# Relative-position scores computed two chunks at a time, with the key-order skew split into its own step and the attention step schedule and PSUM drains rebalanced

A Trainium2 kernel in Tile, reviewed for correctness before it was run.

## The reference

~~~python
import numpy as np
import jax
import jax.numpy as jnp
def _softmax(x, axis=-1):
    return jax.nn.softmax(x, axis=axis)
def _gelu(x):
    return jax.nn.gelu(x, approximate=True)
def _silu(x):
    return jax.nn.silu(x)
def _sigmoid(x):
    return jax.nn.sigmoid(x)
def _layernorm(x, axis=-1, eps=1e-05):
    m = jnp.mean(x, axis=axis, keepdims=True)
    v = jnp.var(x, axis=axis, keepdims=True)
    return (x - m) / jnp.sqrt(v + eps)
def _scatter_add(tgt, idx, src, axis=0):
    return tgt.at[idx].add(src)
def _segment_sum(src, seg, n):
    return jax.ops.segment_sum(src, seg, n)
kernel_name = 'mk_recurrent_d1_jaxref_r4_b70172'
def setup_inputs(seed: int=0):
    np.random.seed(seed)
    _w = jnp.asarray
    def _L0_attn_setup():
        import jax, jax.numpy as jnp
        import numpy as np
        NUM_HEADS = 16
        key = jax.random.key(seed)
        ks = jax.random.split(key, 11)
        B, S, D = (4, 256, 256)
        M = 128
        hd = D // NUM_HEADS
        s = 0.02
        return {'x': jax.random.normal(ks[0], (B, S, D), jnp.float32), 'Wq': jax.random.normal(ks[1], (D, D), jnp.float32) * s, 'bq': jax.random.normal(ks[2], (D,), jnp.float32) * s, 'Wk': jax.random.normal(ks[3], (D, D), jnp.float32) * s, 'bk': jax.random.normal(ks[4], (D,), jnp.float32) * s, 'Wv': jax.random.normal(ks[5], (D, D), jnp.float32) * s, 'bv': jax.random.normal(ks[6], (D,), jnp.float32) * s, 'Wo': jax.random.normal(ks[7], (D, D), jnp.float32) * s, 'bo': jax.random.normal(ks[8], (D,), jnp.float32) * s, 'rel_k': jax.random.normal(ks[9], (2 * M + 1, hd), jnp.float32), 'rel_v': jax.random.normal(ks[10], (2 * M + 1, hd), jnp.float32)}
    _L0_attn_in = _L0_attn_setup()
    def _L0_ffn_setup():
        import jax, jax.numpy as jnp
        import numpy as np
        D = 256
        H = 1024
        E = 8
        B, N = (2, 512)
        key = jax.random.key(seed)
        ks = jax.random.split(key, 5)
        x = jax.random.normal(ks[0], (B, N, D), dtype=jnp.float32)
        W1 = jax.random.normal(ks[1], (E, D, H), dtype=jnp.float32) / np.sqrt(D)
        W2 = jax.random.normal(ks[2], (E, H, D), dtype=jnp.float32) / np.sqrt(H)
        Wg = jax.random.normal(ks[3], (D, E), dtype=jnp.float32) / np.sqrt(D)
        bg = jax.random.normal(ks[4], (E,), dtype=jnp.float32) * 0.01
        return {'x': x, 'W1': W1, 'W2': W2, 'Wg': Wg, 'bg': bg}
    _L0_ffn_in = _L0_ffn_setup()
    _d = {'L0_attn_x': _L0_attn_in['x'], 'L0_attn_Wq': _L0_attn_in['Wq'], 'L0_attn_bq': _L0_attn_in['bq'], 'L0_attn_Wk': _L0_attn_in['Wk'], 'L0_attn_bk': _L0_attn_in['bk'], 'L0_attn_Wv': _L0_attn_in['Wv'], 'L0_attn_bv': _L0_attn_in['bv'], 'L0_attn_Wo': _L0_attn_in['Wo'], 'L0_attn_bo': _L0_attn_in['bo'], 'L0_attn_rel_k': _L0_attn_in['rel_k'], 'L0_attn_rel_v': _L0_attn_in['rel_v'], 'L0_ffn_W1': _L0_ffn_in['W1'], 'L0_ffn_W2': _L0_ffn_in['W2'], 'L0_ffn_Wg': _L0_ffn_in['Wg'], 'L0_ffn_bg': _L0_ffn_in['bg']}
    _x0 = _d['L0_attn_x']
    _d['L0_attn_x'] = jax.random.normal(jax.random.fold_in(jax.random.key(seed), 1), (2, 2048, 256), dtype=_x0.dtype)
    del _x0
    return _d
def reference(L0_attn_x, L0_attn_Wq, L0_attn_bq, L0_attn_Wk, L0_attn_bk, L0_attn_Wv, L0_attn_bv, L0_attn_Wo, L0_attn_bo, L0_attn_rel_k, L0_attn_rel_v, L0_ffn_W1, L0_ffn_W2, L0_ffn_Wg, L0_ffn_bg):
    def _L0_attn_ref(x, Wq, bq, Wk, bk, Wv, bv, Wo, bo, rel_k, rel_v):
        import jax, jax.numpy as jnp
        import numpy as np
        NUM_HEADS = 16
        B, S, D = x.shape
        H = NUM_HEADS
        hd = D // H
        M = (rel_k.shape[0] - 1) // 2
        def proj(W, b):
            return (x @ W.T + b).reshape(B, S, H, hd).transpose(0, 2, 1, 3)
        q = proj(Wq, bq)
        k = proj(Wk, bk)
        v = proj(Wv, bv)
        r = jnp.arange(S)
        idx = jnp.clip(r[None, :] - r[:, None], -M, M) + M
        rpk = rel_k[idx]
        rpv = rel_v[idx]
        content = jnp.einsum('bhqd,bhkd->bhqk', q, k)
        relative = jnp.einsum('bhqd,qkd->bhqk', q, rpk)
        scores = (content + relative) / jnp.sqrt(jnp.float32(hd))
        w = jax.nn.softmax(scores, axis=-1)
        out = jnp.einsum('bhqk,bhkd->bhqd', w, v) + jnp.einsum('bhqk,qkd->bhqd', w, rpv)
        out = out.transpose(0, 2, 1, 3).reshape(B, S, D)
        return out @ Wo.T + bo
    def _L0_ffn_ref(x, W1, W2, Wg, bg):
        import jax, jax.numpy as jnp
        import numpy as np
        D = 256
        H = 1024
        E = 8
        B, N = (2, 512)
        b, n, d = x.shape
        e = Wg.shape[1]
        xf = x.reshape(b * n, d)
        logits = xf @ Wg + bg
        one_hot = jax.nn.one_hot(jnp.argmax(logits, axis=-1), e, dtype=x.dtype)
        h = jax.nn.gelu(jnp.einsum('td,edh->eth', xf, W1), approximate=True)
        y = jnp.einsum('eth,ehd->etd', h, W2)
        out = jnp.einsum('etd,te->td', y, one_hot)
        return out.reshape(b, n, d)
    x = L0_attn_x
    xn = _layernorm(x, axis=-1)
    s = _L0_attn_ref(xn, L0_attn_Wq, L0_attn_bq, L0_attn_Wk, L0_attn_bk, L0_attn_Wv, L0_attn_bv, L0_attn_Wo, L0_attn_bo, L0_attn_rel_k, L0_attn_rel_v)
    g = _silu(_L0_ffn_ref(xn, L0_ffn_W1, L0_ffn_W2, L0_ffn_Wg, L0_ffn_bg))
    x = x + s * g
    return x
_drawn_inputs = setup_inputs
def setup_inputs(seed=0):
    import zlib
    import numpy as np
    out = dict(_drawn_inputs(seed))
    spreads = {}
    factors = {'L0_attn_Wq': 4.998,
     'L0_attn_bq': 8.0,
     'L0_attn_Wk': 8.0,
     'L0_attn_bk': 64.0,
     'L0_attn_Wv': 8.0,
     'L0_attn_bv': 25.07,
     'L0_attn_bo': 7.984,
     'L0_attn_rel_k': 4.4,
     'L0_ffn_bg': 7.518}
    for name, (base, spread) in spreads.items():
        noise = np.random.default_rng([zlib.crc32(name.encode()), seed]).standard_normal(out[name].shape)
        drawn = base * np.exp(spread * noise) if base else spread * noise
        out[name] = jnp.asarray(drawn.astype(out[name].dtype))
    for name, factor in factors.items():
        out[name] = (out[name] * factor).astype(out[name].dtype)
    return out
~~~

## The kernel before

This version passed the check below.

Parts that the change does not touch are left out, as marked.

~~~python
from contextlib import ExitStack
import concourse.bass as bass
import concourse.tile as tile
from concourse import mybir
from concourse._compat import with_exitstack
from concourse.masks import make_identity
F32 = mybir.dt.float32
I32 = mybir.dt.int32
AF = mybir.ActivationFunctionType
ALU = mybir.AluOpType
AX = mybir.AxisListType
PSUM = bass.MemoryType.PSUM
DRAM = bass.MemoryType.DRAM
P = 128
HEADS = 16
HD = 16
HG = 4
NG = HEADS // HG
ONE = 30
RIGHT = 31
SUM = 16
MASS = 17
VW = MASS + 1
LOW = -3.0e38
GREATEST = 1e20
EPS = 1e-5
TB = 512
TE = 256
# ... lines 29 to 52 left out
):
    nc = tc.nc
    B, S, D = x.shape
    T = B * S
    E, _, H = w1.shape
    ND, NH, NT = D // P, H // P, T // P
    NC, NQ = S // P, S // TB
    CB = TB // P
    xf = x.flatten_outer_dims()
    of = out.flatten_outer_dims()
    const = ctx.enter_context(tc.tile_pool(name="const", bufs=1))
    dram = ctx.enter_context(tc.tile_pool(name="dram", bufs=1, space=DRAM))
    ident = const.tile([P, P], F32, name="ident")
    make_identity(nc, ident)
    eps_t = const.tile([P, 1], F32, name="eps_t")
    nc.vector.memset(eps_t, EPS)
    wg_t = const.tile([P, ND, E], F32, name="wg_t")
    nc.sync.dma_start(out=wg_t, in_=wg.rearrange("(k p) e -> p k e", p=P))
    bg_t = const.tile([P, E], F32, name="bg_t")
    nc.sync.dma_start(out=bg_t, in_=bg.partition_broadcast(P))
    rank = const.tile([P, E], F32, name="rank")
    for e in range(E):
        nc.vector.memset(rank[:, e : e + 1], float(E - e))
    def load(name, shape, src):
        t = const.tile(shape, F32, name=name)
# ... lines 78 to 87 left out
    NE = T // TE + E - 1
    AE = TE // P
    gate_d = dram.tile([P, NT * D], F32, name="gate_d")
    xs_d = dram.tile([NE * TE, D], F32, name="xs_d")
    ys_d = dram.tile([NE * TE, D], F32, name="ys_d")
    q_d = dram.tile([D, T], F32, name="q_d")
    qx_d = dram.tile([2 * HEADS, T], F32, name="qx_d")
    k_d = dram.tile([D, T], F32, name="k_d")
    v_d = dram.tile([B * NG * P, NC * HG * VW], F32, name="v_d")
    slot = const.tile([P, NT], I32, name="slot")
    expert = const.tile([P, NE], I32, name="expert")
    with (
        tc.tile_pool(name="ln", bufs=6) as lnp,
        tc.tile_pool(name="ln1", bufs=1) as ln1,
        tc.tile_pool(name="proj", bufs=2) as prp,
        tc.tile_pool(name="lnps", bufs=3, space=PSUM) as lnps,
        tc.tile_pool(name="lgps", bufs=1, space=PSUM) as lgps,
        tc.tile_pool(name="pps", bufs=4, space=PSUM) as pps,
    ):
        xnT = ln1.tile([P, ND, T], F32, name="xnT")
        xn = ln1.tile([P, NT, D], F32, name="xn")
        plog = lgps.tile([P, NT, E], F32, name="plog")
        for i in range(T // TB):
            xt = lnp.tile([P, CB, D], F32, name="xt")
# ... lines 112 to 114 left out
            st = lnp.tile([P, CB, 6], F32, name="st")
            mv = lnp.tile([P, CB, 2], F32, name="mv")
# ... lines 117 to 119 left out
            sd = lnp.tile([P, CB], F32, name="sd")
            nc.scalar.activation(sd, mv[:, :, 1], AF.Sqrt, bias=eps_t)
            rs = lnp.tile([P, CB], F32, name="rs")
# ... lines 123 to 132 left out
            for k in range(ND):
                ps = lnps.tile([P, CB, P], F32, name="tps")
# ... lines 135 to 149 left out
        zrow = ln1.tile([P, 2, D], F32, name="zrow")
# ... lines 151 to 155 left out
        lg = ln1.tile([P, NT, E], F32, name="lg")
# ... lines 157 to 159 left out
        top = ln1.tile([P, NT, 1], F32, name="top")
        nc.vector.tensor_reduce(top, lg, AX.X, ALU.max)
        key = ln1.tile([P, NT, E], F32, name="key")
# ... lines 163 to 166 left out
        top2 = ln1.tile([P, NT, 1], F32, name="top2")
        nc.vector.tensor_reduce(top2, key, AX.X, ALU.max)
        onehot = ln1.tile([P, NT, E], F32, name="onehot")
        nc.vector.tensor_tensor(onehot, key, top2.to_broadcast([P, NT, E]), ALU.is_equal)
        before = ln1.tile([P, P], F32, name="before")
# ... lines 172 to 176 left out
        ones = ln1.tile([P, P], F32, name="ones")
        nc.gpsimd.memset(ones, 1.0)
        flat = onehot.rearrange("p t e -> p (t e)")
        pr = lnps.tile([P, NT, E], F32, name="tps")
        nc.tensor.matmul(pr.rearrange("p t e -> p (t e)"), lhsT=before, rhs=flat, start=True, stop=True)
        pt = lnps.tile([P, NT, E], F32, name="tps")
        nc.tensor.matmul(pt.rearrange("p t e -> p (t e)"), lhsT=ones, rhs=flat, start=True, stop=True)
        tot = ln1.tile([P, NT, E], F32, name="tot")
# ... lines 185 to 187 left out
        while step < NT:
            nxt = ln1.tile([P, NT, E], F32, name=f"run{step}")
# ... lines 190 to 192 left out
        ni = ln1.tile([P, E], I32, name="ni")
# ... lines 194 to 196 left out
        ends = ln1.tile([P, E], F32, name="ends")
        nc.vector.tensor_copy(ends, ni)
        first = ln1.tile([P, E], F32, name="first")
# ... lines 200 to 205 left out
        at = ln1.tile([P, NT, E], F32, name="at")
# ... lines 207 to 210 left out
        slotf = ln1.tile([P, NT, 1], F32, name="slotf")
        nc.vector.tensor_reduce(slotf, at, AX.X, ALU.add)
        nc.vector.tensor_copy(slot, slotf[:, :, 0])
        begin = ln1.tile([P, NE], F32, name="begin")
# ... lines 215 to 218 left out
        over = ln1.tile([P, NE, E], F32, name="over")
# ... lines 220 to 225 left out
        expf = ln1.tile([P, NE, 1], F32, name="expf")
# ... lines 227 to 244 left out
        right = ln1.tile([P, HEADS], F32, name="right")
# ... lines 246 to 250 left out
        for a in range(ND):
            r = ln1.tile([P, HEADS], F32, name=f"right{a}")
# ... lines 253 to 261 left out
        zq = ln1.tile([HEADS, TB], F32, name="zq")
# ... lines 263 to 265 left out
        for n in range(2):
            vt = ln1.tile([P, CB, HEADS, VW], F32, name=f"vt{n}")
            nc.gpsimd.memset(vt, 1.0)
            vts.append(vt)
        for i in range(T // TB):
            cols = slice(i * TB, (i + 1) * TB)
            def project(w, a, bias, scale, dst, name):
                ps = pps.tile([P, TB], F32, name="pp")
# ... lines 274 to 281 left out
                t = prp.tile([P, TB], F32, name=name)
# ... lines 283 to 286 left out
            ps = pps.tile([HEADS, TB], F32, name="pp")
            for a in range(ND):
                nc.tensor.matmul(ps, lhsT=rights[a], rhs=qs[a], start=(a == 0), stop=(a == ND - 1))
            rt = prp.tile([HEADS, TB], F32, name="rt")
# ... lines 291 to 296 left out
            for half in range(2):
                ps = pps.tile([P, 2, HEADS, HD], F32, name="pp")
# ... lines 299 to 315 left out
            for g in range(NG):
                G = b * NG + g
# ... lines 318 to 329 left out
    vdiff = const.tile([P, 1], F32, name="vdiff")
    nc.vector.tensor_tensor(vdiff, rvc[:, 1:2], rvc[:, 0:1], ALU.subtract)
    with (
        tc.tile_pool(name="setup", bufs=1) as sup,
        tc.tile_pool(name="setupps", bufs=2, space=PSUM) as supps,
    ):
        into = sup.tile([P, HG, 32], F32, name="into")
# ... lines 337 to 341 left out
        for g in range(NG):
            ps = supps.tile([P, D], F32, name="so")
# ... lines 344 to 347 left out
    rel0 = const.tile([P, 1], F32, name="rel0")
    nc.vector.tensor_copy(rel0, relk_t[:, 0:1])
    nc.vector.tensor_scalar(relk_t, relk_t, rel0, None, ALU.subtract)
    nc.vector.tensor_tensor(rvd, rvd, rve[:, 0:1, :].to_broadcast([P, 2, HD]), ALU.subtract)
    q_homes, k_homes = [], []
    for n in range(3):
        t = const.tile([P, TB], F32, name=f"q{n}")
        nc.gpsimd.memset(t, 0.0)
        q_homes.append(t)
    for n in range(2):
        t = const.tile([P, S], F32, name=f"kT{n}")
        nc.vector.tensor_copy(t, ones_r.to_broadcast([P, S]))
        k_homes.append(t)
    NCH = B * NG * NC
    NU = NCH // CB
    stat = const.tile([P, NCH, HG, 2], F32, name="stat")
    nc.gpsimd.memset(stat, LOW)
    recs = const.tile([P, NU, CB, HG], F32, name="recs")
    zeros = const.tile([P, HG, P], F32, name="zeros")
    nc.gpsimd.memset(zeros, 0.0)
    mass = const.tile([P, 32], F32, name="mass")
# ... lines 369 to 371 left out
    for n in range(2 * CB):
        z = const.tile([P, HG, 32], F32, name=f"shift{n}")
        nc.gpsimd.memset(z, 0.0)
        shifts.append(z)
    qr_d = []
    for n in range(3):
        z = dram.tile([P, HG * TB], F32, name=f"qr_d{n}")
        nc.sync.dma_start(out=z.rearrange("p (j r) -> p j r", r=TB)[:, :, :P], in_=zeros)
        qr_d.append(z)
    after = mybir.DependencyInfo(mybir.DependencyClass.Sync, mybir.DependencyReason.DATA)
    with (
        tc.tile_pool(name="wexp", bufs=2) as wep,
        tc.tile_pool(name="hid", bufs=2) as hidp,
        tc.tile_pool(name="xps", bufs=2, space=PSUM) as xps,
        tc.tile_pool(name="hps", bufs=4, space=PSUM) as hps,
        tc.tile_pool(name="yps", bufs=2, space=PSUM) as yps,
    ):
        for i in range(NE):
            e = nc.sync.value_load(expert[0:1, i : i + 1], min_val=0, max_val=E - 1)
            w1_t = wep.tile([P, ND, H], F32, name="w1_t")
            nc.sync.dma_start(
                out=w1_t, in_=w1[bass.ds(e, 1), :, :].rearrange("o (k p) h -> p (o k) h", p=P)
            )
            w2_t = wep.tile([P, NH, D], F32, name="w2_t")
            nc.sync.dma_start(
                out=w2_t, in_=w2[bass.ds(e, 1), :, :].rearrange("o (k p) d -> p (o k) d", p=P)
            )
            rows_i = slice(i * TE, (i + 1) * TE)
            xs = hidp.tile([P, AE, D], F32, name="xs")
# ... lines 401 to 403 left out
            for put in scattered:
                tc.add_manual_dep(get, put.name, after, reason="xs_d")
            ps = xps.tile([P, ND, TE], F32, name="xp")
            for k in range(ND):
                for a in range(AE):
                    nc.tensor.transpose(
                        ps[:, k, a * P : (a + 1) * P], xs[:, a, k * P : (k + 1) * P], ident
                    )
            xsT = hidp.tile([P, ND, TE], F32, name="xsT")
            nc.vector.tensor_copy(xsT, ps)
            hT = hidp.tile([P, NH, TE], F32, name="hT")
            for h in range(0, NH, 2):
                ps = hps.tile([P, 2, TE], F32, name="hp")
                for n in range(2):
                    for k in range(ND):
                        nc.tensor.matmul(
                            ps[:, n, :],
                            lhsT=w1_t[:, k, (h + n) * P : (h + n + 1) * P],
# ... lines 422 to 426 left out
            yp = yps.tile([P, AE, D], F32, name="yp")
            for a in range(AE):
                for h in range(NH):
                    nc.tensor.matmul(
                        yp[:, a, :],
                        lhsT=hT[:, h, a * P : (a + 1) * P],
# ... lines 433 to 436 left out
            ys = hidp.tile([P, AE, D], F32, name="ys")
            nc.vector.tensor_copy(ys, yp)
            nc.scalar.dma_start(out=ys_d[rows_i, :].rearrange("(a p) d -> p a d", p=P), in_=ys)
    def chunk(c):
        return slice(c * P, (c + 1) * P)
    def attention(again):
        with ExitStack() as own:
            _attention(own, again)
    def _attention(own, again):
        accp = own.enter_context(tc.tile_pool(name="sacc", bufs=1))
        gop = own.enter_context(tc.tile_pool(name="gout", bufs=2))
        kvp = own.enter_context(tc.tile_pool(name="kv", bufs=2))
        qrp = own.enter_context(tc.tile_pool(name="qr", bufs=1))
        rp = own.enter_context(tc.tile_pool(name="r", bufs=3))
        bandp = own.enter_context(tc.tile_pool(name="band", bufs=2))
        wrtp = own.enter_context(tc.tile_pool(name="wrt", bufs=1))
        smp = own.enter_context(tc.tile_pool(name="small", bufs=2))
        exps = own.enter_context(tc.tile_pool(name="exps", bufs=18))
        finp = own.enter_context(tc.tile_pool(name="fin", bufs=2))
        outp = own.enter_context(tc.tile_pool(name="outp", bufs=1))
        scr = own.enter_context(tc.tile_pool(name="scr", bufs=3, space=DRAM))
        sps = own.enter_context(tc.tile_pool(name="sps", bufs=5, space=PSUM))
        avps = own.enter_context(tc.tile_pool(name="avps", bufs=1, space=PSUM))
        mps = own.enter_context(tc.tile_pool(name="mps", bufs=2, space=PSUM))
        own.enter_context(tc.manual_schedule())
        groups, units, chunks, accs = {}, {}, {}, {}
        def load_q(U):
            G, u = divmod(U, NQ)
            b, g = divmod(G, NG)
            q = q_homes[U % 3]
            t0 = b * S + u * TB
            for j in range(HG):
                h = g * HG + j
                nc.sync.dma_start(
                    out=q[32 * j : 32 * j + HD, :], in_=q_d[h * HD : (h + 1) * HD, t0 : t0 + TB]
                )
                nc.sync.dma_start(
                    out=q[32 * j + ONE : 32 * j + 32, :], in_=qx_d[2 * h : 2 * h + 2, t0 : t0 + TB]
                )
            units[U] = {"G": G, "c0": u * CB, "q": q}
        def load_kv(G):
            b, g = divmod(G, NG)
            kT = k_homes[G % 2]
            for j in range(HG):
                h = g * HG + j
                nc.sync.dma_start(
                    out=kT[32 * j : 32 * j + HD, :],
                    in_=k_d[h * HD : (h + 1) * HD, b * S : (b + 1) * S],
                )
            v = kvp.tile([P, NC, HG, VW], F32, name="v")
            nc.sync.dma_start(out=v.rearrange("p c j x -> p (c j x)"), in_=v_d[G * P : (G + 1) * P, :])
            groups[G] = {"kT": kT, "v": v}
        gates = {}
        def gate(i, stage):
            if stage == 0:
                yt = gates[i] = gop.tile([P, CB * D], F32, name="yt")
                for c in range(CB):
                    t = i * CB + c
                    nc.gpsimd.indirect_dma_start(
                        out=yt[:, c * D : (c + 1) * D],
                        out_offset=None,
                        in_=ys_d,
                        in_offset=bass.IndirectOffsetOnAxis(ap=slot[:, t : t + 1], axis=0),
                    )
                return
            yt = gates.pop(i)
            gt = gop.tile([P, CB * D], F32, name="gt2")
            nc.scalar.activation(gt, yt, AF.Tanh, scale=0.5)
            nc.gpsimd.tensor_scalar(gt, gt, 0.5, 0.5, ALU.mult, ALU.add)
            nc.gpsimd.tensor_tensor(gt, gt, yt, ALU.mult)
            nc.sync.dma_start(out=gate_d[:, i * CB * D : (i + 1) * CB * D], in_=gt)
        def chunk_of(n):
            if n not in chunks:
                un = units[n // CB]
                c = un["c0"] + n % CB
                lo, hi = max(c - 1, 0), min(c + 2, NC)
                far = [(a, True) for a in range(lo)] + [(a, False) for a in range(hi, NC)]
                chunks[n] = {
                    "un": un, "gr": groups[un["G"]], "c": c, "i": n % CB, "lo": lo, "hi": hi,
                    "f0": lo - c + 1, "f1": hi - c + 1, "far": far,
                }
            return chunks[n]
        def off_band(n):
            ch = chunk_of(n)
            q, kT, i = ch["un"]["q"], ch["gr"]["kT"], ch["i"]
            banks = -(-len(ch["far"]) // CB)
            most = smp.tile([P, HG, CB], F32, name="most")
            for s in range(banks):
                keys = ch["far"][s * CB : (s + 1) * CB]
                for j in range(HG):
                    ps = sps.tile([P, TB], F32, name="sp")
                    to = 0
                    for left in (True, False):
                        these = [a for a, side in keys if side == left]
                        if these:
                            rows, w = RIGHT if left else RIGHT + 1, len(these) * P
                            nc.tensor.matmul(
                                ps[:, to : to + w],
                                lhsT=q[32 * j : 32 * j + rows, chunk(i)],
                                rhs=kT[32 * j : 32 * j + rows, these[0] * P : these[0] * P + w],
                                start=True,
                                stop=True,
                            )
                            to += w
                    nc.vector.tensor_reduce(most[:, j, s : s + 1], ps[:, :to], AX.X, ALU.max)
            nc.vector.tensor_reduce(stat[:, n, :, 1:2], most[:, :, :banks], AX.X, ALU.max)
        def rel_scores(n, j):
            ch = chunk_of(n)
            if "qr" not in ch:
                ch["qr"] = qrp.tile([P, HG, 3 * P], F32, name="qr")
                ch["qrs"] = 0
            ps = sps.tile([P, TB], F32, name="sp")
            nc.tensor.matmul(
                ps[:, : 3 * P],
                lhsT=ch["un"]["q"][32 * j : 32 * j + 32, chunk(ch["i"])],
                rhs=relk_t[32 * j : 32 * j + 32, P:],
                start=True,
                stop=True,
            )
            def drain():
                nc.vector.tensor_copy(ch["qr"][:, j, :], ps[:, : 3 * P])
                ch["qrs"] += 1
                if ch["qrs"] < HG:
                    return
                d = qr_d[n % 3]
                nc.sync.dma_start(
                    out=d.rearrange("p (j r) -> p j r", r=TB)[:, :, P:], in_=ch["qr"]
                )
                ch["r"] = rp.tile([P, HG, 3 * P], F32, name="r")
                nc.sync.dma_start(
                    out=ch["r"],
                    in_=bass.AP(
                        d.tensor, d.offset + P - 1, [[HG * TB - 1, P], [TB, HG], [1, 3 * P]]
                    ),
                )
            return drain
        def band_scores(n, j):
            ch = chunk_of(n)
            f0, f1 = ch["f0"], ch["f1"]
            bw = (f1 - f0) * P
            ps = sps.tile([P, TB], F32, name="sp")
            nc.tensor.matmul(
                ps[:, :bw],
                lhsT=ch["un"]["q"][32 * j : 32 * j + RIGHT, chunk(ch["i"])],
                rhs=ch["gr"]["kT"][32 * j : 32 * j + RIGHT, ch["lo"] * P : ch["lo"] * P + bw],
                start=True,
                stop=True,
            )
            def drain():
# ... lines 586 to 597 left out
                if ch["raw"] == HG:
                    nc.vector.tensor_reduce(
                        shifts[n % (2 * CB)][:, :, ONE : ONE + 1], stat[:, n, :, :], AX.X, ALU.max,
                        negate=True,
                    )
            return drain
        def band_weights(n, heads):
            ch = chunk_of(n)
            r, f0, f1 = ch["r"], ch["f0"], ch["f1"]
            for j in heads:
# ... lines 608 to 613 left out
            if j < HG - 1:
                return
            if f0 > 0:
                nc.gpsimd.memset(r[:, :, : f0 * P], 0.0)
            if f1 < 3:
                nc.gpsimd.memset(r[:, :, f1 * P :], 0.0)
            d = scr.tile([P, HG * 3 * P], F32, name="w_d")
            nc.gpsimd.dma_start(out=d, in_=r.rearrange("p j k -> p (j k)"))
            ch["wr"] = bandp.tile([P, HG, 2 * P], F32, name="wr")
            nc.gpsimd.dma_start(
                out=ch["wr"],
                in_=bass.AP(d.tensor, d.offset, [[HG * 3 * P + 1, P], [3 * P, HG], [1, 2 * P]]),
            )
        def put_shifts(U):
            ps = mps.tile([P, TB], F32, name="mp")
            for i in range(CB):
                z = shifts[(U * CB + i) % (2 * CB)]
                nc.tensor.transpose(ps[:, chunk(i)], z.rearrange("p j i -> p (j i)"), ident)
            q = units[U]["q"]
            nc.vector.tensor_tensor(q, ps, q, ALU.add)
        def turn_band(n, part):
            ch = chunk_of(n)
            f0, f1 = ch["f0"], ch["f1"]
            nf = f1 - f0
            if part >= nf:
                return
            if part == 0:
                ch["wt"] = bandp.tile([P, HG * 3, P], F32, name="wt")
            ps = mps.tile([P, HG, P], F32, name="mp")
            for x in range(HG):
                j, f = divmod(part * HG + x, nf)
                nc.tensor.transpose(ps[:, x, :], ch["r"][:, j, chunk(f0 + f)], ident)
            dst = ch["wt"][:, part * HG : (part + 1) * HG, :]
            if part == 1:
                nc.scalar.copy(dst, ps)
            else:
                nc.vector.tensor_copy(dst, ps)
            if part == nf - 1 and f1 == 3:
                ch["wm"] = bandp.tile([P, HG, P], F32, name="wm")
                nc.gpsimd.affine_select(
                    out=ch["wm"],
                    in_=ch["wt"][:, : HG * nf, :].rearrange("p (j f) q -> p j f q", f=nf)[:, :, nf - 1, :],
                    compare_op=ALU.is_ge,
# ... lines 657 to 661 left out
        def turn_rel(n, pair):
            ch = chunk_of(n)
            if pair == 0:
                ch["wrt"] = wrtp.tile([P, HG, 2, P], F32, name="wrt")
            ps = mps.tile([P, 2, 2, P], F32, name="mp")
            for jj in range(2):
                for a in range(2):
                    nc.tensor.transpose(ps[:, jj, a, :], ch["wr"][:, 2 * pair + jj, chunk(a)], ident)
            dst = ch["wrt"][:, 2 * pair : 2 * pair + 2, :, :]
            if pair == 0:
                nc.scalar.copy(dst, ps)
            else:
                nc.vector.tensor_copy(dst, ps)
        def band_values(n):
            ch = chunk_of(n)
            un, v, c, f0, f1 = ch["un"], ch["gr"]["v"], ch["c"], ch["f0"], ch["f1"]
            nf = f1 - f0
            if ch["i"] == 0:
                un["band"] = bandp.tile([P, TB], F32, name="band")
            ps = mps.tile([P, P], F32, name="mp")
            def add(lhsT, rhs, start=False, stop=False):
                for j in range(HG):
                    w = lhsT(j)
                    nc.tensor.matmul(
                        ps[32 * j : 32 * j + w.shape[-1], :], lhsT=w, rhs=rhs(j), start=start,
                        stop=stop, skip_group_check=True,
                    )
            wm = ch["wm"] if f1 == 3 else zeros
            add(lambda j: mass, lambda j: wm[:, j, :], start=True)
            for f in range(f0, f1):
                add(
                    lambda j: v[:, c - 1 + f, j, :MASS],
                    lambda j: ch["wt"][:, j * nf + f - f0, :],
                )
            for a in range(2):
                add(lambda j: rvd[:, a, :], lambda j: ch["wrt"][:, j, a, :], stop=(a == 1))
            nc.scalar.copy(un["band"][:, chunk(ch["i"])], ps)
            del chunks[n]
        def far_tiles(U):
            c0 = units[U]["c0"]
            tiles = [[(kc, 0, TB, RIGHT, 0)] for kc in range(0, c0 - 1)]
            tiles += [[(kc, 0, TB, RIGHT + 1, 0)] for kc in range(c0 + CB + 1, NC)]
            for pair in (((-1, 1, CB), (1, 3, CB)), ((0, 2, CB), (3, 0, 2)), ((4, 0, 3), (2, 0, 1))):
                t, at = [], 0
                for dk, a, e in pair:
                    if 0 <= c0 + dk < NC:
                        t.append((c0 + dk, a * P, e * P, RIGHT if e == CB else RIGHT + 1, at))
                        at += (e - a) * P
                if t:
                    tiles.append(t)
            return tiles
        def far_scores(U, tile_, j, exs):
            un = units[U]
            q, kT = un["q"], groups[un["G"]]["kT"]
            n = sum(e - a for _, a, e, _, _ in tile_)
            ps = sps.tile([P, TB], F32, name="sp")
            for kc, a, e, rows, at in tile_:
                nc.tensor.matmul(
                    ps[:, at : at + e - a],
                    lhsT=kT[32 * j : 32 * j + rows, chunk(kc)],
                    rhs=q[32 * j : 32 * j + rows, a:e],
                    start=True,
                    stop=True,
                )
            def drain():
                exs[j] = exps.tile([P, TB], F32, name="ex")
                nc.scalar.activation(exs[j][:, :n], ps[:, :n], AF.Exp)
            return drain
        def far_values(U, piece, exs):
            un = units[U]
            v = groups[un["G"]]["v"]
            kc, a, e, rows, at = piece
            cols = MASS if rows == RIGHT else VW
            for j in range(HG):
                nc.tensor.matmul(
                    un["av"][32 * j : 32 * j + cols, a:e],
                    lhsT=v[:, kc, j, :cols],
                    rhs=exs[j][:, at : at + e - a],
                    start=False,
                    stop=False,
                    skip_group_check=True,
                )
        def open_values(U):
            units[U]["av"] = avps.tile([P, TB], F32, name="av")
            nc.vector.memset(units[U]["av"], 0.0)
        def close_values(U):
            un = units[U]
            un["o"] = finp.tile([P, TB], F32, name="o")
            nc.vector.tensor_tensor(un["o"], un["av"], un["band"], ALU.add)
        def finish(U, stage):
            un = units[U]
            o, c0 = un["o"], un["c0"]
            b, g = divmod(un["G"], NG)
            if stage == 0:
                ps = mps.tile([P, CB, HG, 32], F32, name="mp")
                for i in range(CB):
                    nc.tensor.transpose(
                        ps[:, i, :, :].rearrange("p j i -> p (j i)"), o[:, chunk(i)], ident
                    )
                nc.vector.reciprocal(recs[:, U, :, :], ps[:, :, :, SUM])
                un["rec"] = smp.tile([P, CB, HG, 32], F32, name="recw")
                nc.gpsimd.tensor_copy(
                    un["rec"], recs[:, U, :, :].unsqueeze(3).to_broadcast([P, CB, HG, 32])
                )
                return
            if stage == 1:
                ps = mps.tile([P, TB], F32, name="mp")
                for i in range(CB):
                    nc.tensor.transpose(
                        ps[:, chunk(i)], un["rec"][:, i, :, :].rearrange("p j i -> p (j i)"), ident
                    )
                nc.vector.tensor_tensor(o, ps, o, ALU.mult)
                return
            i = 2 * (stage - 2)
            c = c0 + i
            if g == 0 and c == 0:
                accs[b] = accp.tile([P, NC, D], F32, name="sacc")
            ps = mps.tile([P, 2, D], F32, name="mp")
            for n in range(2):
                nc.tensor.matmul(
                    ps[:, n, :], lhsT=o[:, chunk(i + n)], rhs=wo_t[:, g, :], start=True, stop=True
                )
            sc = accs[b][:, c : c + 2, :]
            if g == 0:
                nc.vector.tensor_tensor(sc, ps, bo_t.unsqueeze(1).to_broadcast([P, 2, D]), ALU.add)
                return
            nc.vector.tensor_tensor(sc, ps, sc, ALU.add)
            if g < NG - 1:
                return
            t0 = b * NC + c
            src = slice(t0 * P, (t0 + 2) * P)
            gt = outp.tile([P, 2, D], F32, name="gt")
            nc.sync.dma_start(
                out=gt.rearrange("p c d -> p (c d)"), in_=gate_d[:, t0 * D : (t0 + 2) * D]
            )
            xt = outp.tile([P, 2, D], F32, name="xo")
            nc.sync.dma_start(out=xt, in_=xf[src, :].rearrange("(c p) d -> p c d", p=P))
            nc.gpsimd.tensor_tensor(gt, gt, sc, ALU.mult)
            nc.gpsimd.tensor_tensor(xt, xt, gt, ALU.add)
            nc.sync.dma_start(out=of[src, :].rearrange("(c p) d -> p c d", p=P), in_=xt)
        if again:
            for n in range(NCH):
                if n % NC == 0:
                    load_kv(n // NC)
                if n % CB == 0:
                    load_q(n // CB)
                off_band(n)
            chunks.clear()
        load_q(0)
        load_kv(0)
        for drain in [rel_scores(0, j) for j in range(HG)]:
            drain()
        values = []
        queues = [[] for _ in range(HG)]
        credit, step = 0, 0
        open_values(0)
        def halves(tile_):
            for kc, a, e, rows, at in tile_:
                w = min(e - a, 2 * P)
                for x in range(0, e - a, w):
                    yield kc, a + x, min(a + x + w, e), rows, at + x
        def give_values(share):
            nonlocal credit
            credit = min(credit + share, 8 * P)
            while values and values[0][3] <= step and 2 * credit >= values[0][1][2] - values[0][1][1]:
                U, piece, exs, _, last = values.pop(0)
                far_values(U, piece, exs)
                credit -= piece[2] - piece[1]
                if last:
                    close_values(U)
# ... lines 832 to 836 left out
        while n < NCH or values or any(queues) or n <= NCH + 2 * CB + 1:
            U, i = divmod(n, CB)
            G, m = divmod(n, NC)
            live = n < NCH
            if i == 0 and 0 < U <= NU:
                tiles = far_tiles(U - 1)
                for t in tiles:
                    exs = {}
                    for j in range(HG):
                        queues[j].append((U - 1, t, exs, step + 2, t is tiles[-1]))
                even = [len(tiles) * (x + 1) // CB - len(tiles) * x // CB for x in range(CB)]
            if not live:
                steps = max(5, max(len(x) for x in queues)) if n >= NCH + CB else 5
            else:
                steps = 2 + (even[i] if U > 0 else 3)
            rel_at, band_at = (0, 0, 1, 2), tuple(steps - 3 + x for x in (0, 1, 2, 2))
            small = {}
            def at(k, what, *args):
                small.setdefault(k, []).append((what, args))
            if i == 0 and 0 < U <= NU:
                at(0, put_shifts, U - 1)
            if live and i == 1 and U + 1 < NU:
                at(2, load_q, U + 1)
            if live and m == 6 and (G + 1) * NC < NCH:
                at(0, load_kv, G + 1)
            if not again:
                if 2 <= n < 2 + T // TB:
                    at(3, gate, n - 2, 0)
                if 4 <= n < 4 + T // TB:
                    at(2, gate, n - 4, 1)
            if 0 <= n - 3 < NCH:
                at(1, band_values, n - 3)
            if 0 <= n - 2 < NCH:
                at(0, turn_band, n - 2, 2)
                at(4, turn_rel, n - 2, 0)
                at(4, turn_rel, n - 2, 1)
            if 0 <= n - 1 < NCH:
                for k, heads in ((0, (0,)), (1, (1, 2)), (2, (3,))):
                    at(k, band_weights, n - 1, heads)
                for part in range(2):
                    at(2, turn_band, n - 1, part)
            Uf, stage = divmod(n - 2, CB)
            if 0 <= Uf - 2 < NU:
                at(0, finish, Uf - 2, stage)
            for k in range(steps):
                drains, filled = [], []
                for j in range(HG):
                    if n + 1 < NCH and k == rel_at[j]:
                        filled.append((1, j, rel_scores, (n + 1, j), None))
                    elif live and k == band_at[j]:
                        filled.append((1, j, band_scores, (n, j), None))
                    elif queues[j] and queues[j][0][3] <= step:
                        Uv, t, exs, _, last = queues[j].pop(0)
                        filled.append((0, j, far_scores, (Uv, t, j, exs), last))
                mine = [x for x in filled if x[0] == 0]
                other = [x for x in filled if x[0] == 1]
                filled = []
                while mine or other:
                    filled += mine[:1] + other[:1]
                    mine, other = mine[1:], other[1:]
                drains = [what(*args) for _, _, what, args, _ in filled]
                for drain in drains:
                    drain()
                for what, args in small.get(k, []):
                    what(*args)
                if not live:
                    give_values(5 * P)
                elif k % 2:
                    give_values((5 if k == 1 else 7) * P)
                step += 1
                for kind, j, _, args, last in filled:
                    if kind == 0 and len(args[3]) == HG and not args[3].get("given"):
                        Uv, t, _, exs = args
                        exs["given"] = True
                        pieces = list(halves(t))
                        for x, piece in enumerate(pieces):
                            values.append([Uv, piece, exs, step, last and x == len(pieces) - 1])
            n += 1
    attention(False)
    with (
        tc.tile_pool(name="flag", bufs=1) as fp,
        tc.tile_pool(name="flagps", bufs=1, space=PSUM) as fps,
    ):
        ok = fp.tile([P, NU * CB * HG], F32, name="ok")
        nc.vector.reciprocal(ok, recs.rearrange("p u c j -> p (u c j)"))
        nc.vector.tensor_scalar(ok, ok, 10.0 * GREATEST, GREATEST, ALU.min, ALU.is_lt)
        least = fp.tile([P, 1], F32, name="least")
        nc.vector.tensor_reduce(least, ok, AX.X, ALU.min)
        every = fp.tile([P, P], F32, name="every")
        nc.gpsimd.memset(every, 1.0)
        ps = fps.tile([P, 1], F32, name="count")
        nc.tensor.matmul(ps, lhsT=every, rhs=least, start=True, stop=True)
        flag = const.tile([P, 1], I32, name="flag")
        nc.vector.tensor_scalar(flag, ps, -1.0, float(P), ALU.mult, ALU.add)
    again = nc.values_load(flag[0:1, 0:1], min_val=0, max_val=P)
    with tc.If(again > 0):
        attention(True)
def _heads(w):
    import numpy as np
    wide = np.zeros((*w.shape[:-1], HEADS, 32), w.dtype)
    wide[..., :HD] = w.reshape(*w.shape[:-1], HEADS, HD)
    return wide
def _layout(i):
    import numpy as np
    a = {k[3:]: np.asarray(v) for k, v in i.items()}
    D = a["attn_x"].shape[-1]
# ... lines 943 to 950 left out
    return {
# ... lines 952 to 961 left out
        "relk_cols": np.tile(rk[[0, -1]].T, (P // HD, 1)),
# ... lines 963 to 971 left out
def kernel(**inputs):
# ... lines 973 to 977 left out
    for name, a in _layout(inputs).items():
        a = np.ascontiguousarray(a)
        arrays[f"in_{name}_dram"] = a
        args[name] = nc.dram_tensor(
            f"in_{name}_dram", a.shape, mybir.dt.from_np(a.dtype), kind="ExternalInput"
        ).ap()
    args["out"] = nc.dram_tensor("out_0_dram", args["x"].shape, F32, kind="ExternalOutput").ap()
    with tile.TileContext(nc) as tc:
        attn_moe_gate_kernel(tc, **args)
    r = run_bass_kernel_spmd(nc, [arrays], core_ids=[0])
    return r.results[0]["out_0_dram"]
~~~

## The change

The relative scores of a chunk need only 256 distinct columns, because every key further right repeats the last one. `rel_scores` therefore computes two neighbouring chunks into one PSUM bank per head, and drains both with a single copy. A new `to_keys` fills in the repeated columns and does the DRAM round trip that skews the scores into key order. The step plan is re-cut around this, with fixed shares of far tiles, a larger value credit and an earlier `load_q`, and several PSUM drains move from ScalarE to VectorE so that ScalarE is left to the exponentials.

~~~diff
--- before.py
+++ after.py
@@ -542,35 +542,39 @@
             nc.vector.tensor_reduce(stat[:, n, :, 1:2], most[:, :, :banks], AX.X, ALU.max)
         def rel_scores(n, j):
             ch = chunk_of(n)
             if "qr" not in ch:
-                ch["qr"] = qrp.tile([P, HG, 3 * P], F32, name="qr")
-                ch["qrs"] = 0
+                ch["qr"] = qrp.tile([P, 2, HG, 3 * P], F32, name="qr")
+                chunk_of(n + 1)["qr"] = ch["qr"]
             ps = sps.tile([P, TB], F32, name="sp")
-            nc.tensor.matmul(
-                ps[:, : 3 * P],
-                lhsT=ch["un"]["q"][32 * j : 32 * j + 32, chunk(ch["i"])],
-                rhs=relk_t[32 * j : 32 * j + 32, P:],
-                start=True,
-                stop=True,
-            )
+            for x in range(2):
+                nc.tensor.matmul(
+                    ps[:, 2 * x * P : 2 * (x + 1) * P],
+                    lhsT=ch["un"]["q"][32 * j : 32 * j + 32, chunk(ch["i"] + x)],
+                    rhs=relk_t[32 * j : 32 * j + 32, P : 3 * P],
+                    start=True,
+                    stop=True,
+                )
             def drain():
-                nc.vector.tensor_copy(ch["qr"][:, j, :], ps[:, : 3 * P])
-                ch["qrs"] += 1
-                if ch["qrs"] < HG:
-                    return
-                d = qr_d[n % 3]
-                nc.sync.dma_start(
-                    out=d.rearrange("p (j r) -> p j r", r=TB)[:, :, P:], in_=ch["qr"]
-                )
-                ch["r"] = rp.tile([P, HG, 3 * P], F32, name="r")
-                nc.sync.dma_start(
-                    out=ch["r"],
-                    in_=bass.AP(
-                        d.tensor, d.offset + P - 1, [[HG * TB - 1, P], [TB, HG], [1, 3 * P]]
-                    ),
+                nc.vector.tensor_copy(
+                    ch["qr"][:, :, j, : 2 * P], ps.rearrange("p (x r) -> p x r", x=2)
                 )
             return drain
+        def to_keys(n):
+            ch = chunk_of(n)
+            qr = ch["qr"][:, n % 2, :, :]
+            nc.vector.tensor_copy(
+                qr[:, :, 2 * P :], qr[:, :, 2 * P - 1 : 2 * P].to_broadcast([P, HG, P])
+            )
+            d = qr_d[n % 3]
+            nc.sync.dma_start(out=d.rearrange("p (j r) -> p j r", r=TB)[:, :, P:], in_=qr)
+            ch["r"] = rp.tile([P, HG, 3 * P], F32, name="r")
+            nc.sync.dma_start(
+                out=ch["r"],
+                in_=bass.AP(
+                    d.tensor, d.offset + P - 1, [[HG * TB - 1, P], [TB, HG], [1, 3 * P]]
+                ),
+            )
         def band_scores(n, j):
             ch = chunk_of(n)
             f0, f1 = ch["f0"], ch["f1"]
             bw = (f1 - f0) * P
@@ -643,12 +647,9 @@
             for x in range(HG):
                 j, f = divmod(part * HG + x, nf)
                 nc.tensor.transpose(ps[:, x, :], ch["r"][:, j, chunk(f0 + f)], ident)
             dst = ch["wt"][:, part * HG : (part + 1) * HG, :]
-            if part == 1:
-                nc.scalar.copy(dst, ps)
-            else:
-                nc.vector.tensor_copy(dst, ps)
+            nc.vector.tensor_copy(dst, ps)
             if part == nf - 1 and f1 == 3:
                 ch["wm"] = bandp.tile([P, HG, P], F32, name="wm")
                 nc.gpsimd.affine_select(
                     out=ch["wm"],
@@ -666,13 +667,9 @@
             ps = mps.tile([P, 2, 2, P], F32, name="mp")
             for jj in range(2):
                 for a in range(2):
                     nc.tensor.transpose(ps[:, jj, a, :], ch["wr"][:, 2 * pair + jj, chunk(a)], ident)
-            dst = ch["wrt"][:, 2 * pair : 2 * pair + 2, :, :]
-            if pair == 0:
-                nc.scalar.copy(dst, ps)
-            else:
-                nc.vector.tensor_copy(dst, ps)
+            nc.vector.tensor_copy(ch["wrt"][:, 2 * pair : 2 * pair + 2, :, :], ps)
         def band_values(n):
             ch = chunk_of(n)
             un, v, c, f0, f1 = ch["un"], ch["gr"]["v"], ch["c"], ch["f0"], ch["f1"]
             nf = f1 - f0
@@ -694,9 +691,9 @@
                     lambda j: ch["wt"][:, j * nf + f - f0, :],
                 )
             for a in range(2):
                 add(lambda j: rvd[:, a, :], lambda j: ch["wrt"][:, j, a, :], stop=(a == 1))
-            nc.scalar.copy(un["band"][:, chunk(ch["i"])], ps)
+            nc.vector.tensor_copy(un["band"][:, chunk(ch["i"])], ps)
             del chunks[n]
         def far_tiles(U):
             c0 = units[U]["c0"]
             tiles = [[(kc, 0, TB, RIGHT, 0)] for kc in range(0, c0 - 1)]
@@ -810,8 +807,9 @@
         load_q(0)
         load_kv(0)
         for drain in [rel_scores(0, j) for j in range(HG)]:
             drain()
+        to_keys(0)
         values = []
         queues = [[] for _ in range(HG)]
         credit, step = 0, 0
         open_values(0)
@@ -819,11 +817,11 @@
             for kc, a, e, rows, at in tile_:
                 w = min(e - a, 2 * P)
                 for x in range(0, e - a, w):
                     yield kc, a + x, min(a + x + w, e), rows, at + x
-        def give_values(share):
+        def give_values(columns):
             nonlocal credit
-            credit = min(credit + share, 8 * P)
+            credit = min(credit + columns, 10 * P)
             while values and values[0][3] <= step and 2 * credit >= values[0][1][2] - values[0][1][1]:
                 U, piece, exs, _, last = values.pop(0)
                 far_values(U, piece, exs)
                 credit -= piece[2] - piece[1]
@@ -843,21 +841,22 @@
                 for t in tiles:
                     exs = {}
                     for j in range(HG):
                         queues[j].append((U - 1, t, exs, step + 2, t is tiles[-1]))
-                even = [len(tiles) * (x + 1) // CB - len(tiles) * x // CB for x in range(CB)]
+                share = (3, 4, 3, len(tiles) - 10)
             if not live:
                 steps = max(5, max(len(x) for x in queues)) if n >= NCH + CB else 5
             else:
-                steps = 2 + (even[i] if U > 0 else 3)
-            rel_at, band_at = (0, 0, 1, 2), tuple(steps - 3 + x for x in (0, 1, 2, 2))
+                steps = (2 - i % 2) + (share[i] if U > 0 else 3 + i % 2)
+            rel_at = range(HG) if n % 2 == 0 and n + 2 < NCH else [None] * HG
+            band_at = range(steps - HG, steps)
             small = {}
             def at(k, what, *args):
                 small.setdefault(k, []).append((what, args))
             if i == 0 and 0 < U <= NU:
                 at(0, put_shifts, U - 1)
             if live and i == 1 and U + 1 < NU:
-                at(2, load_q, U + 1)
+                at(0, load_q, U + 1)
             if live and m == 6 and (G + 1) * NC < NCH:
                 at(0, load_kv, G + 1)
             if not again:
                 if 2 <= n < 2 + T // TB:
@@ -867,10 +866,12 @@
             if 0 <= n - 3 < NCH:
                 at(1, band_values, n - 3)
             if 0 <= n - 2 < NCH:
                 at(0, turn_band, n - 2, 2)
-                at(4, turn_rel, n - 2, 0)
-                at(4, turn_rel, n - 2, 1)
+                at(min(4, steps - 1), turn_rel, n - 2, 0)
+                at(min(4, steps - 1), turn_rel, n - 2, 1)
+            if n + 1 < NCH:
+                at(1, to_keys, n + 1)
             if 0 <= n - 1 < NCH:
                 for k, heads in ((0, (0,)), (1, (1, 2)), (2, (3,))):
                     at(k, band_weights, n - 1, heads)
                 for part in range(2):
@@ -880,10 +881,10 @@
                 at(0, finish, Uf - 2, stage)
             for k in range(steps):
                 drains, filled = [], []
                 for j in range(HG):
-                    if n + 1 < NCH and k == rel_at[j]:
-                        filled.append((1, j, rel_scores, (n + 1, j), None))
+                    if k == rel_at[j]:
+                        filled.append((1, j, rel_scores, (n + 2, j), None))
                     elif live and k == band_at[j]:
                         filled.append((1, j, band_scores, (n, j), None))
                     elif queues[j] and queues[j][0][3] <= step:
                         Uv, t, exs, _, last = queues[j].pop(0)
@@ -901,9 +902,9 @@
                     what(*args)
                 if not live:
                     give_values(5 * P)
                 elif k % 2:
-                    give_values((5 if k == 1 else 7) * P)
+                    give_values((6 if k == 1 else 8) * P)
                 step += 1
                 for kind, j, _, args, last in filled:
                     if kind == 0 and len(args[3]) == HG and not args[3].get("given"):
                         Uv, t, _, exs = args
~~~

## The check

The check is the build for the chip, then a run in the instruction-level simulator with its race detector on. The run must end, and the outputs must be finite and agree with the reference within bounds. The ways it can end:

A. it passes
B. a data race: two accesses to the same memory (SBUF, PSUM or DRAM) that nothing orders, a PSUM bank conflict among them
C. a semaphore race: a wait that different increments can meet, or an increment or clear that is not ordered with a wait and can change what the wait sees
D. deadlock or hang: instructions wait on each other for ever, whether the build finds the cycle, the simulator stops, or the run times out
E. NaN or inf turns up in an output or on the way
F. wrong values: finite, but they differ from the reference by more than the check allows
G. a read of memory that was never written or still holds another tile's data, or an access out of bounds
H. the build refuses the kernel: no space, an operand or instruction that the hardware rules do not allow, or a check of the builder such as low-precision accumulation
I. the chip stops the program with an error

## The review, before the run

Constants: NC=16, CB=4, NCH=128, NU=32.

**Column algebra: safe.** The skewed read puts key offset x of query p at column `P-1-p+x`. Column 3P-1 is the clipped index 256, and every later column repeats it. Computing `relk_t[..., P : 3 * P]` and broadcasting local column 2P-1 over `2 * P :` gives the old values. The two matmuls write disjoint halves of one 2 KiB bank, each as a complete group.

**Step plan: safe.** `far_tiles` returns 14, 13, 13, 14 tiles for c0=0, 4, 8, 12.
- The shares (3,4,3,len-10) give 5,5,5 and 4 or 5 steps.
- `rel_at` and `band_at` would collide only with 4 steps on an even n. Four steps occur only at i=3, where `rel_at` is all None.
- `turn_rel` is clamped to the last step.

**Earlier `load_q`: safe.** It overwrites the home used by unit U-2. Far scores left over from U-2 are at most 0, 1, 2, 2 per head. They go at k=0 and k=1 of unit U's i=0, before `load_q(U+1)` at i=1. Chunk n+2 is first needed at i=2.

**`exps` (18 slots): safe.** Tracing a 14-tile unit with value credits of 6P and 8P, about 14 tiles are live at worst. Values keep up, and `close_values` precedes `finish`.

**`r` (3 slots): safe.** `turn_band(n-2, 2)` at k=0 makes the last read before `to_keys(n+1)` at k=1 takes the slot.

**`sps` (5), `mps` (2), `wrt` (1): safe.** At most four score banks are open before their drains. `wrt` is read at the next iteration's k=1, before it is rewritten.

**`qr`: least trusted.** The pool is still `tc.tile_pool(name="qr", bufs=1)`. Formerly a tile was filled and sent by DMA inside one iteration, so it was finished with before the next began. Now one tile serves a pair and lives longer:
- Before the loop, `rel_scores(0, j)` fills tile A for chunks 0 and 1. `to_keys(0)` reads half 0.
- At n=0, k=0, `rel_scores(2, 0)` finds no "qr" for chunk 2 and calls `qrp.tile`. Its drain, `nc.vector.tensor_copy(ch["qr"][:, :, j, : 2 * P], ...)`, is the first write of tile B.
- At n=0, k=1, `at(1, to_keys, n + 1)` runs `to_keys(1)`. It writes A's last columns on VectorE, then reads A's half 1 by DMA.

B needs A's only slot. A is released only after `to_keys(1)`, whose VectorE copy is emitted after B's first write on the same engine. Smalls run after the drains of their step, so k=0 definitely comes first. Every even n with n + 2 < NCH repeats the pattern: pair (n+2, n+3) opens at k=0 while chunk n+1 still waits for k=1.

Ordinary Tile scheduling might slip the `to_keys` copy ahead of the blocked drain. This region enters `tc.manual_schedule()`, and the careful emission of drains and smalls only makes sense if emission order is kept. VectorE then has B's write at its head, waiting for work queued behind it. That is a slot cycle, which the build should find. Two slots, or `to_keys(n+1)` emitted before the k=0 drains, would break it.

**Remaining doubts.** The `qr` tile doubles from 6 KiB to 12 KiB per partition, and the omitted lines prevent a full SBUF total. Whether manual scheduling forbids all VectorE reordering is inferred from its name and use. If reordering is allowed, nothing else found would fail. A stale read is unlikely because Tile tracks A's accessors until release.

Chances: A 17%, B 1%, C 1%, D 70%, E 1%, F 3%, G 2%, H 4%, I 1%.

Forecast: D

## The result

The version deadlocked.

~~~text
DeadlockException: Deadlock detected!
Tile sp_2790 (needed by I-2791, InstMatmult from kernel.py::582) is waiting for a slot of tag 'sp' (without tag= or offset=, a tile's tag is its name) of pool 'sps' (bufs=5); all of that tag's slots are held by sp_2768, sp_2772, sp_2774, sp_2783, sp_2785.
Tile qr_2767 (needed by I-2771, InstTensorCopy from kernel.py::558) is waiting for a slot of tag 'qr' (without tag= or offset=, a tile's tag is its name) of pool 'qr' (bufs=1); all of that tag's slots are held by qr_2744.
If the tiles on a line above must be live at the same time, raise bufs= for their tag or give some of them another tag.
  line 986, in kernel: with tile.TileContext(nc) as tc:
~~~

## The repair

A later version passed the same check. Against the failing version:

~~~diff
--- before.py
+++ after.py
@@ -841,19 +841,19 @@
                 for t in tiles:
                     exs = {}
                     for j in range(HG):
                         queues[j].append((U - 1, t, exs, step + 2, t is tiles[-1]))
                 share = (3, 4, 3, len(tiles) - 10)
             if not live:
                 steps = max(5, max(len(x) for x in queues)) if n >= NCH + CB else 5
             else:
                 steps = (2 - i % 2) + (share[i] if U > 0 else 3 + i % 2)
-            rel_at = range(HG) if n % 2 == 0 and n + 2 < NCH else [None] * HG
+            rel_at = (4, 1, 2, 3) if n % 2 == 0 and n + 2 < NCH else [None] * HG
             band_at = range(steps - HG, steps)
             small = {}
             def at(k, what, *args):
                 small.setdefault(k, []).append((what, args))
             if i == 0 and 0 < U <= NU:
                 at(0, put_shifts, U - 1)
             if live and i == 1 and U + 1 < NU:
                 at(0, load_q, U + 1)
             if live and m == 6 and (G + 1) * NC < NCH:
@@ -864,19 +864,19 @@
                 if 4 <= n < 4 + T // TB:
                     at(2, gate, n - 4, 1)
             if 0 <= n - 3 < NCH:
                 at(1, band_values, n - 3)
             if 0 <= n - 2 < NCH:
                 at(0, turn_band, n - 2, 2)
                 at(min(4, steps - 1), turn_rel, n - 2, 0)
                 at(min(4, steps - 1), turn_rel, n - 2, 1)
             if n + 1 < NCH:
-                at(1, to_keys, n + 1)
+                at(0, to_keys, n + 1)
             if 0 <= n - 1 < NCH:
                 for k, heads in ((0, (0,)), (1, (1, 2)), (2, (3,))):
                     at(k, band_weights, n - 1, heads)
                 for part in range(2):
                     at(2, turn_band, n - 1, part)
             Uf, stage = divmod(n - 2, CB)
             if 0 <= Uf - 2 < NU:
                 at(0, finish, Uf - 2, stage)
             for k in range(steps):
~~~

## Which parts matter

Each of these was run through the same check:

- only the part of the repair at lines 850 to 850 (from `rel_at = range(HG) if n % 2 == 0 and n + 2 < NCH else [None] * HG`) of the failing version: deadlocked ("DeadlockException: Deadlock detected! / Tile qr_2769 (needed by I-2774, InstTensorCopy from kernel.py::558) is waiting for a slot of tag 'qr' (without tag= or offset=, a tile's tag is its name) of pool 'qr' (bufs=1); all of that tag's slots are held by qr_2744. / Tile sp_2793 (needed by I-2794, InstMatmult from kernel.py::550) is waiting for a slot of tag 'sp' (without tag= or offset=, a tile's tag is its name) of pool 'sps' (bufs=5); all of that tag's slots are held by sp_2770, sp_2779, sp_2781, sp_2786, sp_2788.")
- only the part of the repair at lines 873 to 873 (from `at(1, to_keys, n + 1)`) of the failing version: deadlocked, as before

## Why

**The fault.** The change makes one `qr` tile serve two chunks, through `chunk_of(n + 1)["qr"] = ch["qr"]`, while the pool keeps `tc.tile_pool(name="qr", bufs=1)`. The tile is finished with only after `to_keys` of its second chunk. The new schedule first writes the next pair's tile before that.

The emission order at n=0 can be counted, because tiles and instructions share one numbering and both reports fit the count. There U=0, so `steps` is 5, `band_at` is 1 to 4 and `rel_at = range(HG)`.

- Before the loop, qr_2744 is filled for chunks 0 and 1, and `to_keys(0)` reads half 0.
- k=0: `rel_scores(2, 0)` makes qr_2767 and sp_2768, with two matmuls (2769, 2770). Its drain, at line 558, is I-2771, the first write of qr_2767.
- k=1: `band_scores(0, 0)` takes sp_2772 and `rel_scores(2, 1)` takes sp_2774. Their drains follow. Then `at(1, to_keys, n + 1)` emits `to_keys(1)`, whose `nc.vector.tensor_copy` and DMA are the last uses of qr_2744.
- k=2: sp_2783 and sp_2785.
- k=3: `band_scores(0, 2)` wants sp_2790 for I-2791, at line 582.

In code order the waiter I-2771 comes first, and the holder's last users come after it. I-2771 waits for the slot of qr_2744. That slot is freed only after `to_keys(1)`, whose copy stands behind I-2771 on VectorE. The region is under `tc.manual_schedule()`, and nothing moved that copy forward.

The `sps` line of the message is a consequence. TensorE ran on and filled five banks. The drain of sp_2768 is I-2771 itself, and the other four drains come after it. A sixth bank is therefore not available.

**The repair.** Two lines are needed together:

- `at(0, to_keys, n + 1)` puts the last use of the old tile in step 0.
- `rel_at = (4, 1, 2, 3)` leaves no `rel_scores` in step 0, so the new tile is first written in step 1.

Within a step, drains run before the `small` list, so either line alone fails, and the runs show it:

- With only the `rel_at` line, step 1 emits the drain of `rel_scores(2, 1)` (I-2774, line 558) before `to_keys(1)` in the same step. qr_2769 then waits for qr_2744.
- With only the `to_keys` line, `rel_scores(2, 0)` still drains in step 0 ahead of `to_keys(1)`. This run deadlocked as well.

Together they cure the fault: each tile's last use is emitted before the next tile's first write, so one slot is enough. Head 0 at k=4 is always reached, because an even n with n+2 < NCH has 5 steps. `turn_band(n - 2, 2)` is still appended to the step-0 list before `to_keys`, so the three `r` slots also hold.

The moved PSUM drains, the credit limits, `share` and the earlier `load_q` have no part in the fault. The version that passed keeps them.

**Not settled.** Setting `bufs=2` on `qr` should also break the cycle, at 12 KiB more per partition. This is not run, and the omitted lines do not show whether it fits. The `band_scores` drain is partly left out. Its engine is inferred to be VectorE, because sp_2772 is still held here, while in the `rel_at`-only run the band bank drained before I-2774 is not among the holders.

## On a chip

The build stops with the exception, so no program reaches a chip. If the same order were emitted with its waits it would hang there too, since the Trainium skill's page on PSUM says that VectorE's queue is strict FIFO and the copy that frees the slot stands behind the one that waits; this was not run.

## The review in hindsight

The review was right, and the deciding step was to place both accesses in emission order: the drain of `rel_scores(2, 0)` at k=0 against `to_keys(1)` at k=1, with "Smalls run after the drains of their step". The tool's I-2771, qr_2767 and qr_2744 match that account.

Its doubt, whether `tc.manual_schedule()` lets VectorE copies be reordered, was left open and lowered the forecast. The deadlock shows that the needed reordering did not happen.

The `sps` line of the message does not contradict the review, which cleared `sps` with "At most four score banks are open before their drains". That count holds in emission order and supposes that the drains advance. Once VectorE stops at the `qr` write, TensorE fills all five banks and the sixth request appears in the message. This is an effect of the same cycle and did not change the forecast.

Its proposed reordering, `to_keys(n+1)` ahead of the k=0 drains, was not run as such. The repair puts `to_keys(n+1)` ahead of the next tile's first write by moving it to step 0, after that step's drains, and by moving head 0 from step 0 to step 4.

## What to carry to other kernels

When a tile's life is stretched over more trips, for instance by sharing it between two chunks, recount the slots of its tag. Write down in emission order the last use of the old tile and the first write of the new one. With one slot under a manual schedule, check that the last use does not stand, directly or through what it waits for, behind the first write on an engine's queue; the order inside a step (drains before later work) counts as much as the step number. When a deadlock message names several tags, start with the one whose waiter was emitted earliest (here the lowest instruction number, not the lowest line); the others may only be engines that ran on until their slots were full.
